# Pacing the Pool engine's row gathers in the first and third layers with waits on the preceding slot's gather semaphores

A Trainium2 kernel in raw Bass, reviewed for correctness before it was run.

## The reference

~~~python
import numpy as np
import jax
import jax.numpy as jnp
def _softmax(x, axis=-1):
    return jax.nn.softmax(x, axis=axis)
def _gelu(x):
    return jax.nn.gelu(x, approximate=True)
def _silu(x):
    return jax.nn.silu(x)
def _sigmoid(x):
    return jax.nn.sigmoid(x)
def _layernorm(x, axis=-1, eps=1e-05):
    m = jnp.mean(x, axis=axis, keepdims=True)
    v = jnp.var(x, axis=axis, keepdims=True)
    return (x - m) / jnp.sqrt(v + eps)
def _scatter_add(tgt, idx, src, axis=0):
    return tgt.at[idx].add(src)
def _segment_sum(src, seg, n):
    return jax.ops.segment_sum(src, seg, n)
kernel_name = 'mk_gnn_preln_d4_gnn_r8_e872c0'
def setup_inputs(seed: int=0):
    np.random.seed(seed)
    _w = jnp.asarray
    def _rec_inputs():
        import jax
        import jax.numpy as jnp
        _gk = jax.random.key(seed)
        x = -0.000202 + 1 * jax.random.normal(jax.random.fold_in(_gk, 1), (12500, 64), jnp.float32)
        src = jax.random.randint(jax.random.fold_in(_gk, 2), (400000,), 0, 12500, jnp.int32)
        dst = jax.random.randint(jax.random.fold_in(_gk, 3), (400000,), 0, 12500, jnp.int32)
        _o = jnp.argsort(dst, stable=True)
        src = src[_o]
        dst = dst[_o]
        edge_attr_32 = 0.000196303 + 1.00016 * jax.random.normal(jax.random.fold_in(_gk, 12), (400000, 32), jnp.float32)
        return (x, src, dst, edge_attr_32)
    x, src, dst, edge_attr_32 = _rec_inputs()
    def _L0_gnn_setup():
        import jax, jax.numpy as jnp
        import numpy as np
        N_NODES = 12500
        N_EDGES = 200000
        IN_CH = 64
        OUT_CH = 64
        key = jax.random.key(seed)
        ks = jax.random.split(key, 6)
        x = jax.random.normal(ks[0], (N_NODES, IN_CH), dtype=jnp.float32)
        edge_index = jax.random.randint(ks[1], (2, N_EDGES), 0, N_NODES, dtype=jnp.int64)
        W1 = jax.random.normal(ks[2], (2 * IN_CH, OUT_CH), dtype=jnp.float32) * (1.0 / np.sqrt(2 * IN_CH))
        b1 = jnp.zeros((OUT_CH,), dtype=jnp.float32)
        W2 = jax.random.normal(ks[3], (OUT_CH, OUT_CH), dtype=jnp.float32) * (1.0 / np.sqrt(OUT_CH))
        b2 = jnp.zeros((OUT_CH,), dtype=jnp.float32)
        return {'x': x, 'edge_index': edge_index, 'W1': W1, 'b1': b1, 'W2': W2, 'b2': b2}
    _L0_gnn_all = _L0_gnn_setup()
    _L0_gnn_in = {k: v for k, v in _L0_gnn_all.items() if k in ('W1', 'b1', 'W2', 'b2')}
    del _L0_gnn_all
    def _L1_gnn_setup():
        import jax, jax.numpy as jnp
        import numpy as np
        N_NODES = 12500
        N_EDGES = 200000
        IN_C, HID_C, OUT_C = (64, 128, 64)
        def _sage_conv(x, src, dst, W_l, b, W_r, num_nodes):
            msg = x[src]
            agg = jax.ops.segment_sum(msg, dst, num_segments=num_nodes)
            deg = jax.ops.segment_sum(jnp.ones((src.shape[0],), dtype=x.dtype), dst, num_segments=num_nodes)
            mean = agg / jnp.maximum(deg, 1.0)[:, None]
            return mean @ W_l + b + x @ W_r
        key = jax.random.key(seed)
        ks = jax.random.split(key, 6)
        x = jax.random.normal(ks[0], (N_NODES, IN_C), dtype=jnp.float32)
        edge_index = jax.random.randint(ks[1], (2, N_EDGES), 0, N_NODES, dtype=jnp.int64)
        W1_l = jax.random.normal(ks[2], (IN_C, HID_C), dtype=jnp.float32) / np.sqrt(IN_C)
        b1 = jnp.zeros((HID_C,), dtype=jnp.float32)
        W1_r = jax.random.normal(ks[3], (IN_C, HID_C), dtype=jnp.float32) / np.sqrt(IN_C)
        W2_l = jax.random.normal(ks[4], (HID_C, OUT_C), dtype=jnp.float32) / np.sqrt(HID_C)
        b2 = jnp.zeros((OUT_C,), dtype=jnp.float32)
        W2_r = jax.random.normal(ks[5], (HID_C, OUT_C), dtype=jnp.float32) / np.sqrt(HID_C)
        return {'x': x, 'edge_index': edge_index, 'W1_l': W1_l, 'b1': b1, 'W1_r': W1_r, 'W2_l': W2_l, 'b2': b2, 'W2_r': W2_r}
    _L1_gnn_all = _L1_gnn_setup()
    _L1_gnn_in = {k: v for k, v in _L1_gnn_all.items() if k in ('W1_l', 'b1', 'W1_r', 'W2_l', 'b2', 'W2_r')}
    del _L1_gnn_all
    def _L2_gnn_setup():
        import jax, jax.numpy as jnp
        import numpy as np
        N_NODES = 6250
        N_EDGES = 100000
        F_X = 64
        F_E = 32
        H = 128
        F_OUT = 64
        def scatter_mean(vals, idx, num_segments):
            s = jax.ops.segment_sum(vals, idx, num_segments=num_segments)
            cnt = jax.ops.segment_sum(jnp.ones((vals.shape[0],), dtype=vals.dtype), idx, num_segments=num_segments)
            return s / jnp.maximum(cnt, 1.0)[:, None]
        key = jax.random.key(seed)
        ks = jax.random.split(key, 12)
        x = jax.random.normal(ks[0], (N_NODES, F_X), dtype=jnp.float32)
        edge_index = jax.random.randint(ks[1], (2, N_EDGES), 0, N_NODES)
        edge_attr = jax.random.normal(ks[2], (N_EDGES, F_E), dtype=jnp.float32)
        def lin(k, fan_in, fan_out):
            kw, kb = jax.random.split(k)
            bound = 1.0 / np.sqrt(fan_in)
            W = jax.random.uniform(kw, (fan_in, fan_out), minval=-bound, maxval=bound, dtype=jnp.float32)
            b = jax.random.uniform(kb, (fan_out,), minval=-bound, maxval=bound, dtype=jnp.float32)
            return (W, b)
        W1, b1 = lin(ks[3], F_X + F_E, H)
        W2, b2 = lin(ks[4], H, F_OUT)
        W3, b3 = lin(ks[5], F_X + F_OUT, H)
        W4, b4 = lin(ks[6], H, F_OUT)
        return {'x': x, 'edge_index': edge_index, 'edge_attr': edge_attr, 'W1': W1, 'b1': b1, 'W2': W2, 'b2': b2, 'W3': W3, 'b3': b3, 'W4': W4, 'b4': b4}
    _L2_gnn_all = _L2_gnn_setup()
    _L2_gnn_in = {k: v for k, v in _L2_gnn_all.items() if k in ('W1', 'b1', 'W2', 'b2', 'W3', 'b3', 'W4', 'b4')}
    del _L2_gnn_all
    def _L3_gnn_setup():
        import jax, jax.numpy as jnp
        import numpy as np
        key = jax.random.key(seed)
        k1, k2, k3 = jax.random.split(key, 3)
        N, E, D = (12500, 156250, 64)
        feat = jax.random.normal(k1, (N, D), dtype=jnp.float32)
        src = jax.random.randint(k2, (E,), 0, N, dtype=jnp.int32)
        dst = jax.random.randint(k3, (E,), 0, N, dtype=jnp.int32)
        return {'feat': feat, 'src': src, 'dst': dst, 'n_nodes': N}
    _L3_gnn_all = _L3_gnn_setup()
    _L3_gnn_in = {k: v for k, v in _L3_gnn_all.items() if k in ()}
    del _L3_gnn_all
    return {'x': x, 'src': src, 'dst': dst, 'edge_attr_32': edge_attr_32, 'L0_gnn_W1': _L0_gnn_in['W1'], 'L0_gnn_b1': _L0_gnn_in['b1'], 'L0_gnn_W2': _L0_gnn_in['W2'], 'L0_gnn_b2': _L0_gnn_in['b2'], 'L1_gnn_W1_l': _L1_gnn_in['W1_l'], 'L1_gnn_b1': _L1_gnn_in['b1'], 'L1_gnn_W1_r': _L1_gnn_in['W1_r'], 'L1_gnn_W2_l': _L1_gnn_in['W2_l'], 'L1_gnn_b2': _L1_gnn_in['b2'], 'L1_gnn_W2_r': _L1_gnn_in['W2_r'], 'L2_gnn_W1': _L2_gnn_in['W1'], 'L2_gnn_b1': _L2_gnn_in['b1'], 'L2_gnn_W2': _L2_gnn_in['W2'], 'L2_gnn_b2': _L2_gnn_in['b2'], 'L2_gnn_W3': _L2_gnn_in['W3'], 'L2_gnn_b3': _L2_gnn_in['b3'], 'L2_gnn_W4': _L2_gnn_in['W4'], 'L2_gnn_b4': _L2_gnn_in['b4']}
def reference(x, src, dst, edge_attr_32, L0_gnn_W1, L0_gnn_b1, L0_gnn_W2, L0_gnn_b2, L1_gnn_W1_l, L1_gnn_b1, L1_gnn_W1_r, L1_gnn_W2_l, L1_gnn_b2, L1_gnn_W2_r, L2_gnn_W1, L2_gnn_b1, L2_gnn_W2, L2_gnn_b2, L2_gnn_W3, L2_gnn_b3, L2_gnn_W4, L2_gnn_b4):
    import jax
    import jax.numpy as jnp
    def _L0_gnn_ref(x, edge_index, W1, b1, W2, b2):
        import jax, jax.numpy as jnp
        import numpy as np
        N_NODES = 12500
        N_EDGES = 200000
        IN_CH = 64
        OUT_CH = 64
        src = edge_index[0]
        dst = edge_index[1]
        x_i = x[dst]
        x_j = x[src]
        edge_features = jnp.concatenate([x_i, x_j - x_i], axis=-1)
        h = jax.nn.relu(edge_features @ W1 + b1)
        edge_messages = h @ W2 + b2
        out = jax.ops.segment_max(edge_messages, dst, num_segments=x.shape[0])
        return jnp.where(jnp.isfinite(out), out, jnp.zeros_like(out))
    def _L1_gnn_ref(x, edge_index, W1_l, b1, W1_r, W2_l, b2, W2_r):
        import jax, jax.numpy as jnp
        import numpy as np
        N_NODES = 12500
        N_EDGES = 200000
        IN_C, HID_C, OUT_C = (64, 128, 64)
        def _sage_conv(x, src, dst, W_l, b, W_r, num_nodes):
            msg = x[src]
            agg = jax.ops.segment_sum(msg, dst, num_segments=num_nodes)
            deg = jax.ops.segment_sum(jnp.ones((src.shape[0],), dtype=x.dtype), dst, num_segments=num_nodes)
            mean = agg / jnp.maximum(deg, 1.0)[:, None]
            return mean @ W_l + b + x @ W_r
        src, dst = (edge_index[0], edge_index[1])
        n = x.shape[0]
        h = _sage_conv(x, src, dst, W1_l, b1, W1_r, n)
        h = jax.nn.relu(h)
        out = _sage_conv(h, src, dst, W2_l, b2, W2_r, n)
        return out
    def _L2_gnn_ref(x, edge_index, edge_attr, W1, b1, W2, b2, W3, b3, W4, b4):
        import jax, jax.numpy as jnp
        import numpy as np
        N_NODES = 6250
        N_EDGES = 100000
        F_X = 64
        F_E = 32
        H = 128
        F_OUT = 64
        def scatter_mean(vals, idx, num_segments):
            s = jax.ops.segment_sum(vals, idx, num_segments=num_segments)
            cnt = jax.ops.segment_sum(jnp.ones((vals.shape[0],), dtype=vals.dtype), idx, num_segments=num_segments)
            return s / jnp.maximum(cnt, 1.0)[:, None]
        row, col = (edge_index[0], edge_index[1])
        h = jnp.concatenate([x[row], edge_attr], axis=1)
        h = jax.nn.relu(h @ W1 + b1)
        h = h @ W2 + b2
        agg = scatter_mean(h, col, x.shape[0])
        g = jnp.concatenate([x, agg], axis=1)
        g = jax.nn.relu(g @ W3 + b3)
        return g @ W4 + b4
    def _L3_gnn_ref(feat, src, dst, n_nodes):
        import jax, jax.numpy as jnp
        import numpy as np
        messages = feat[src]
        out = jax.ops.segment_sum(messages, dst, num_segments=n_nodes)
        return out
    edge_index = jnp.stack([src, dst])
    h = jnp.maximum(_layernorm(x, axis=-1), 0.0)
    x = x + _L0_gnn_ref(h, edge_index, L0_gnn_W1, L0_gnn_b1, L0_gnn_W2, L0_gnn_b2)
    h = jnp.maximum(_layernorm(x, axis=-1), 0.0)
    x = x + _L1_gnn_ref(h, edge_index, L1_gnn_W1_l, L1_gnn_b1, L1_gnn_W1_r, L1_gnn_W2_l, L1_gnn_b2, L1_gnn_W2_r)
    h = jnp.maximum(_layernorm(x, axis=-1), 0.0)
    x = x + _L2_gnn_ref(h, edge_index, edge_attr_32, L2_gnn_W1, L2_gnn_b1, L2_gnn_W2, L2_gnn_b2, L2_gnn_W3, L2_gnn_b3, L2_gnn_W4, L2_gnn_b4)
    h = jnp.maximum(_layernorm(x, axis=-1), 0.0)
    x = x + _L3_gnn_ref(h, src, dst, 12500)
    return x
_drawn_inputs = setup_inputs
def setup_inputs(seed=0):
    import zlib
    import numpy as np
    out = dict(_drawn_inputs(seed))
    spreads = {'L0_gnn_b1': (0.0, 0.375),
     'L0_gnn_b2': (0.0, 0.1),
     'L1_gnn_b1': (0.0, 0.373),
     'L1_gnn_b2': (0.0, 0.1)}
    factors = {'edge_attr_32': 8.0,
     'L2_gnn_W1': 7.033,
     'L2_gnn_b1': 8.0,
     'L2_gnn_W2': 4.106,
     'L2_gnn_b2': 31.134,
     'L2_gnn_b3': 4.435,
     'L2_gnn_b4': 3.139}
    for name, (base, spread) in spreads.items():
        noise = np.random.default_rng([zlib.crc32(name.encode()), seed]).standard_normal(out[name].shape)
        drawn = base * np.exp(spread * noise) if base else spread * noise
        out[name] = jnp.asarray(drawn.astype(out[name].dtype))
    for name, factor in factors.items():
        out[name] = (out[name] * factor).astype(out[name].dtype)
    return out
~~~

## The kernel before

This version passed the check below.

Parts that the change does not touch are left out, as marked.

~~~python
import numpy as np
import concourse.bass as bass
from concourse import mybir
from contextlib import ExitStack
F32 = mybir.dt.float32
BF16 = mybir.dt.bfloat16
I32 = mybir.dt.int32
I16 = mybir.dt.int16
U8 = mybir.dt.uint8
F16 = mybir.dt.float16
ALU = mybir.AluOpType
ACT = mybir.ActivationFunctionType
AX = mybir.AxisListType.X
PART = 128
NODES, D = 12500, 64
EDGES, DE = 400000, 32
HID = 128
TILES = EDGES // PART
BLOCKS = -(-NODES // PART)
NODES_PAD = BLOCKS * PART
LAST_ROWS = NODES - (BLOCKS - 1) * PART
SLOT = 4
SLOTS = 4
UNROLL = SLOT * SLOTS
ITERS = -(-(TILES + BLOCKS - 1) // UNROLL)
STEPS = ITERS * UNROLL
SLOT_E = SLOT * PART
PAIRS_E = SLOT_E // 2
MAPPED = -(-STEPS // PART) * PART
MAP_CHUNKS = MAPPED // PART
STEP_COLS = MAPPED + UNROLL
CLERKS = 125
GRAINS = 16
PARTS_G = 15
CH = 7
CHUNKS = BLOCKS // CH
CH_N = CH * PART
BIG = 1.5e38
EPS = 1e-5
HALF_V = STEPS // 2
SEAM_FROM = STEPS - 3
SEAM_TO = 2
DEPTH = 2 * SLOTS
AHEAD = 6
SCAN_LAG = 9
GROUP = 2
SLOT_G = 8
HALF_G = SLOT_G // 2
GROUPS = (ITERS * SLOTS + SLOTS) * SLOT_G
GROUP_CHUNKS = -(-GROUPS // (2 * PART)) * 2
GROUP_COLS = 256
HOT = GROUP * BLOCKS
WIN_STEP = GRAINS
WINDOW = PART
WINDOWS = -(-(EDGES // WIN_STEP + 1) // 16) * 16
EDGES_PAD = (WINDOWS - 1) * WIN_STEP + WINDOW
NOWHERE = 1 << 14
REAL_CHUNKS = NODES_PAD // GROUP // PART
CODE = 4
NO_CODE = 500
BATCH = 4
MAP_BATCHES = -(-MAP_CHUNKS // BATCH)
GROUP_BATCHES = -(-REAL_CHUNKS // BATCH)
MAP_FIRST = 3 * BATCH
PER_CLERK = CHUNKS * PARTS_G
TILE_WORDS = 2 * PART + 1
ADJ_BLOCKS = ITERS * SLOTS * SLOT_G * GROUP // PART
HALF_B = BLOCKS // 2
ADJ_CUT = 25
MAP_COLS = 416
MAP_MMS = MAPPED // MAP_COLS
def gnn_kernel(nc, A, out):
    ctx = ExitStack()
    with ctx:
        def sb(name, shape, dt=F32, stack=ctx):
            return stack.enter_context(nc.sbuf_tensor(name, shape, dt))
        def dram(name, shape, dt=F32):
            return nc.dram_tensor(name, shape, dt).ap()
        ctx.enter_context(nc.allow_non_contiguous_dma(reason="a few single words for each partition"))
        sems = {}
        def S(name):
            if name not in sems:
                sems[name] = ctx.enter_context(nc.semaphore(name))
            return sems[name]
        adjacency = [dram(f"adjacency{k}", (ADJ_BLOCKS, PART, HALF_B * PART), BF16) for k in range(2)]
        step_rows = dram("step_rows", (2, MAPPED), I16)
        step_rel = dram("step_rel", (MAPPED, PART), I16)
# ... lines 88 to 91 left out
        z_table = dram("z_table", (NODES_PAD, D))
        r_table = dram("r_table", (NODES_PAD, HID))
        h3_table = dram("h3_table", (NODES_PAD, D))
        blocked = "(g p) f -> p g f"
# ... lines 96 to 99 left out
        ACC_WORDS = (BLOCKS + 1) * (D + 1)
        P_WORDS = max((BLOCKS + 1) * 3 * D, BLOCKS * 3 * (D + 1)) // 2
# ... lines 102 to 115 left out
        eps_t = sb("eps_t", [PART, 1])
        idx = sb("idx", [PART, DEPTH, SLOT], I32)
        ones_col = sb("ones_col", [PART, 1])[:, :]
        rows = sb("rows", [PART, SLOTS, SLOT, HID])
        w_pq = sb("w_pq", [D + 1, 2 * D])
        w_msg = sb("w_msg", [2 * D, 2 * D])
        b2_max = sb("b2_max", [PART, D])
        seam = sb("seam", [PART, BLOCKS])
        w1_cat = sb("w1_cat", [2 * D, HID])
        w2_cat = sb("w2_cat", [HID, 2 * D])
        b1_col = sb("b1_col", [HID, 1])
        b2_row = sb("b2_row", [PART, D])
        w_r = sb("w_r", [D + 1, HID])
        w_e = sb("w_e", [SLOT * DE, HID])
        w_agg = sb("w_agg", [HID, D])
        b_agg = sb("b_agg", [D + 1, D])
        w3_h = sb("w3_h", [D + 1, HID])
        w_fold = sb("w_fold", [HID, HID])
        w3_a = sb("w3_a", [D, HID])
        b3_col = sb("b3_col", [HID, 1])
        w4 = sb("w4", [HID, D])
        b4_row = sb("b4_row", [PART, D])
        def acc(width):
# ... lines 139 to 143 left out
        squares = big[:, 0:BLOCKS * D].rearrange("p (g f) -> p g f", f=D)
        rows0 = rows[:, :, :, :].rearrange("p s k f -> p (s k f)").rearrange("p (n k f) -> p n k f", n=DEPTH, f=D)
        ps = ctx.enter_context(nc.psum_tensor("ps", [PART, 8, 512], F32))
        def stage(make):
# ... lines 148 to 150 left out
        def code_bufs(a):
# ... lines 152 to 154 left out
            return dict(hot=codes[:, 0:GROUP_CHUNKS * PART], low=codes[:, GROUP_CHUNKS * PART:2 * GROUP_CHUNKS * PART],
                        got=got, near_i=a("near_i", [PART, ADJ_BLOCKS + 1], I32), near_cur=a("near_cur", [PART, 1], I32), near_got=a("near_got", [PART, GRAINS], I32), bad=a("bad", [PART, REAL_CHUNKS]), sum=a("bad_sum", [PART, 1]),
                        id=a("node_id", [PART, BLOCKS]), last=a("node_last", [PART, BLOCKS]), in_tile=a("node_in_tile", [PART, BLOCKS]),
                        own=a("node_own", [PART, BLOCKS]), last_i=a("node_last_i", [PART, BLOCKS], I32), slot=a("node_slot", [PART, BLOCKS], I32),
                        seam_i=a("seam_i", [PART, 4], I16), seam_m=a("seam_m", [PART, 1], BF16), seam_f=a("seam_f", [PART, 6]),
                        near=big[:, ACC_WORDS - ADJ_BLOCKS * GRAINS:ACC_WORDS].bitcast(I32).rearrange("p (g e) -> p g e", e=GRAINS),
                        test=big[:, 10 * PAIRS_E:10 * PAIRS_E + BLOCKS * GRAINS].rearrange("p (g e) -> p g e", e=GRAINS))
        def adj_bufs(a):
# ... lines 163 to 188 left out
        def l0_loop_bufs(a):
            pairs = lambda n, bufs: big[:, n * PAIRS_E:(n + bufs) * PAIRS_E].rearrange("p (b e) -> p b e", b=bufs)
            rel = a("rel_row", [PART, 2, 2, SLOT_E], I16)
            over = rel[:, :, :, :].rearrange("p b n e -> p (b n e)")[:, 0:2 * CH * D].bitcast(F32)
            return dict(rel=rel, mask=a("mask_row", [PART, DEPTH, PAIRS_E], BF16), over=over.rearrange("p (g f) -> p g f", f=D),
                        ohT=a("ohT", [PART, 2, SLOT_E], BF16), carry=a("carry", [PART, D]),
                        joined=pairs(0, 2), pre=pairs(2, 2), scan=pairs(4, 2), scanT=pairs(6, SLOTS))
        def sum_bufs(a):
            return dict(oh=a("oh_sum", [PART, SLOTS, SLOT, PART]))
        def l1_bufs(a):
            return dict(cat=a("cat1", [PART, CH, 2 * D]), catT=a("catT", [PART, CH_N]), h1T=a("h1T", [PART, CH_N]),
                        zst=a("zst", [PART, CH, D]), spare=a("zspare", [PART, CH, D]))
        rows_w = rows[:, :, :, :].rearrange("p s k f -> p (s k f)")
        PAIR = dict(cat=rows_w[:, 0:2 * PART].rearrange("p (b f) -> p b f", b=2), catT=rows_w[:, 2 * PART:4 * PART],
                    h1T=rows_w[:, 4 * PART:6 * PART], sums=rows_w[:, 6 * PART:6 * PART + 2 * (D + 1)].rearrange("p (b f) -> p b f", b=2),
                    inv=rows_w[:, 7 * PART + 16:7 * PART + 18],
                    spare=rows_w[:, 8 * PART:8 * PART + CH * D].rearrange("p (g f) -> p g f", f=D), z=squares)
        def l2_pre_bufs(a):
            return dict(hc=a("hc2", [PART, CH, D]), hT=a("hT2", [D + 1, CH_N]), rst=a("rst", [PART, CH, HID]))
        def l2_loop_bufs(a):
            return dict(oh=a("oh2", [PART, SLOTS, SLOT, PART]), ea=a("ea", [SLOT * DE, SLOTS, PART]),
                        act=a("act2", [PART, 2, SLOT, HID]))
        def l2_post_bufs(a):
            return dict(m=a("m2", [PART, 2, CH, HID]), hi=a("hi", [PART, 2, CH, D + 1]), mT=a("mT", [PART, CH_N]),
                        hT=a("hTi", [D + 1, CH_N]), gT=a("gT", [PART, CH_N]), squares=a("squares", [PART, CH, D]),
                        spare=a("pieces_spare", [PART, CH, D]), norm=a("norm", [PART, 2, 4, CH]))
        with ExitStack() as l0_stack:
            kept = lambda name, shape, dt=F32: sb(name, shape, dt, l0_stack)
            GRP = code_bufs(kept)
            MP, L0 = stage(lambda a: (prep_bufs(a), l0_bufs(a)))
            ADJ = adj_bufs(kept)
            L0E = stage(l0_loop_bufs)
        SUM, L1, L2R, RING = (stage(m) for m in (sum_bufs, l1_bufs, l2_pre_bufs, ring_bufs))
        L2E, L2P = stage(lambda a: (l2_loop_bufs(a), l2_post_bufs(a)))
        L3 = dict(sums=rows[:, 0, 0, :].rearrange("p (b f) -> p b f", b=2))
        def bad_groups(eng):
            eng.wait_ge(S("bad_known"), 1)
# ... lines 226 to 229 left out
        NORMS = ("l0", "l1a", "l2", "l3")
        DENSE = {"l1a": 0, "l1b": 1, "l3": 2}
# ... lines 232 to 238 left out
        def _(sp):
# ... lines 240 to 290 left out
            def node_rows(n, b):
                if not isinstance(n, int) or n >= SLOTS:
                    sp.wait_ge(S("l0_ohT"), n - 2)
                sp.dma_start(L0E["rel"][:, b, :, :].rearrange("p n e -> p (n e)"),
                             step_rel[bass.ds(n * SLOT, 2 * SLOT), :].rearrange("v e -> (v e)").unsqueeze(0)
                             .to_broadcast([PART, 2 * SLOT_E])).then_inc(S(f"l0_rel{b}"), 16)
            def mask_rows(g, q):
                if not isinstance(g, int) or g >= 2:
                    sp.wait_ge(S("l0_scan"), g * SLOTS - SLOTS)
                streams = step_mask[bass.ds(g * UNROLL, UNROLL), :].rearrange("(n h j) e -> h n j e", n=SLOTS, h=2)
# ... lines 301 to 309 left out
            def store_part(b, part):
                if part == 0:
                    sp.wait_ge(S("l0_evac"), b * 16 + 16)
                half, first = part // 2, (part % 2) * ADJ_CUT
                count = HALF_B - ADJ_CUT if first else ADJ_CUT
                sp.dma_start(adjacency[half][bass.ds(b, 1), :, first * PART:(first + count) * PART].rearrange("o p f -> (o p) f"),
                             adj_out[:, bass.ds(b % 2, 1), half * HALF_B + first:half * HALF_B + first + count, :]
# ... lines 317 to 321 left out
            def slot_ahead(b, s, stores=True):
                n = b * DEPTH + (AHEAD + s)
                place = AHEAD + s
                if s % 2 == 0 and (not isinstance(n, int) or n < ITERS * SLOTS + 2):
                    node_rows(n, place // 2 % 2)
                g = b * 2 + (1 + s // SLOTS)
                if s % SLOTS == 0 and (not isinstance(g, int) or g < ITERS):
                    mask_rows(g, (1 + s // SLOTS) % 2)
                if stores and s < 4:
                    store_part(b - 1, s)
                m = b * DEPTH + (place - SCAN_LAG)
                if s % 2 and (not isinstance(m, int) or 0 <= m < ITERS * SLOTS):
                    store_scan(m, b * (DEPTH // 2) + (place - SCAN_LAG) // 2, (place - SCAN_LAG) // 2 % 2)
            for s in range(DEPTH):
                slot_ahead(0, s, False)
            with sp.Fori(1, ADJ_BLOCKS - 1) as b:
                for s in range(DEPTH):
                    slot_ahead(b, s)
            for s in range(ITERS * SLOTS + SCAN_LAG - (ADJ_BLOCKS - 1) * DEPTH - AHEAD):
                slot_ahead(ADJ_BLOCKS - 1, s)
            for b in range(2):
                sp.wait_ge(S(f"scan_stored{b}"), 16 * ITERS)
# ... lines 344 to 346 left out
            for part in range(4):
                store_part(ADJ_BLOCKS - 1, part)
            sp.wait_ge(S("adj_stored"), 4 * 16 * ADJ_BLOCKS)
            sp.dma_start(x_sb[:, 0:BLOCKS - 1, :],
                         A["x"][0:(BLOCKS - 1) * PART, :].rearrange(blocked, p=PART)).then_inc(S("x_loaded"), 16)
# ... lines 352 to 356 left out
                    if not first:
                        sp.wait_ge(S("adj_used"), b * 2 + (used + k - 3))
                    sp.dma_start(RING["adj"][:, k, :, :].rearrange("p h j -> p (h j)"),
                                 adjacency[k % 2][bass.ds(b + k // 2, 1), :, :].rearrange("o p f -> (o p) f")
                                 ).then_inc(S(f"adj_half{k}"), 16)
                for k in range(4):
                    half(0, k, layer != "l1b")
                with sp.Fori(1, HALF_B) as i:
                    for k in range(4):
                        half(i * 2, k, False)
            bad = bad_groups(sp)
            sp.wait_ge(S("sum_nodes"), 1)
            with sp.If(bad == 0):
                adjacency_blocks("l1a")
                adjacency_blocks("l1b")
            with sp.Else():
                sp.dma_start(h1_table.rearrange(blocked, p=PART), h_sb[:, :, :]).then_inc(S("sum_table"), 16)
                with sp.Fori(0, CHUNKS) as c:
                    sp.wait_ge(S("z_staged"), c + 1)
                    sp.dma_start(z_table[bass.ds(c * CH_N, CH_N), :].rearrange(blocked, p=PART), L1["zst"][:, :, :]
                                 ).then_inc(S("z_stored"), 16)
                sp.wait_ge(S("z_stored"), 16 * CHUNKS)
            with sp.Fori(0, CHUNKS) as c:
                sp.wait_ge(S("r_staged"), c + 1)
                sp.dma_start(r_table[bass.ds(c * CH_N, CH_N), :].rearrange(blocked, p=PART), L2R["rst"][:, :, :]
                             ).then_inc(S("r_stored"), 16)
            sp.wait_ge(S("sum_nodes"), 3)
            with sp.If(bad == 0):
                adjacency_blocks("l3")
            with sp.Else():
                sp.dma_start(h3_table.rearrange(blocked, p=PART), h_sb[:, :, :]).then_inc(S("sum_table"), 16)
                finish(sp)
        @block.gpsimd
        def _(pool):
            nc.gpsimd.memset(x_sb[:, BLOCKS - 1, :], 0.0).then_inc(S("x_zeroed"), 1)
            nc.gpsimd.iota(iota_f[:, :], [[1, PART]], base=0, channel_multiplier=0,
                           allow_small_or_imprecise_dtypes=True).then_inc(S("iotas"), 1)
            nc.gpsimd.iota(iota_p[:, :], [[0, 1]], base=0, channel_multiplier=1,
                           allow_small_or_imprecise_dtypes=True).then_inc(S("iotas"), 1)
            nc.gpsimd.iota(iota_hot[:, :], [[CODE, BLOCKS], [1, GROUP]], base=0, channel_multiplier=0,
                           allow_small_or_imprecise_dtypes=True).then_inc(S("iotas"), 1)
            pool.wait_ge(S("map_idx"), 1)
            for c in range(MAP_CHUNKS):
                nc.gpsimd.indirect_dma_start(out=GRP["got"][:, c, :], out_offset=None, in_=A["tile_table"],
                                             in_offset=bass.IndirectOffsetOnAxis(MP["cur"][:, c:c + 1], 0)).then_inc(S("map_got"), 16)
            def gathers0():
                with pool.Fori(0, ADJ_BLOCKS) as b:
                    for s in range(DEPTH):
                        pool.wait_ge(S("l0_idx"), b * DEPTH + (s + 1))
                        pool.sem_inc(S("pool_begun"), 1)
                        if s == 0:
                            nc.gpsimd.indirect_dma_start(out=GRP["near_got"][:, :], out_offset=None, in_=A["dst"].rearrange("(t e) -> t e", e=GRAINS),
                                                         in_offset=bass.IndirectOffsetOnAxis(GRP["near_cur"][:, 0:1], 0)
                                                         ).then_inc(S("near_got"), 16)
                        for k in range(SLOT):
                            nc.gpsimd.indirect_dma_start(
                                out=rows0[:, s, k, :], out_offset=None, in_=q_table,
                                in_offset=bass.IndirectOffsetOnAxis(idx[:, s, k:k + 1], 0)).then_inc(S(f"l0_rows{s}"), 16)
            def gathers(layer, table, width, turn=0):
                ready = turn * (ITERS + 1) * SLOTS
                with pool.Fori(0, ITERS) as i:
                    for s in range(SLOTS):
                        pool.wait_ge(S(f"{layer}_idx"), i * SLOTS + (ready + s + 1))
                        pool.sem_inc(S("pool_begun"), 1)
                        for k in range(SLOT):
                            nc.gpsimd.indirect_dma_start(
                                out=rows[:, s, k, 0:width], out_offset=None, in_=table,
                                in_offset=bass.IndirectOffsetOnAxis(idx[:, s, k:k + 1], 0)).then_inc(S(f"{layer}_rows{s}"), 16)
            pool.wait_ge(S("l0_h"), CHUNKS)
            pool.wait_ge(S("group_idx"), 1)
            for t in range(GROUP_BATCHES):
                if t >= BATCH:
                    pool.wait_ge(S("group_rows"), t - BATCH + 1)
                for c in range(t * BATCH, min((t + 1) * BATCH, REAL_CHUNKS)):
                    nc.gpsimd.indirect_dma_start(out=MP["win"][:, c, :, :].rearrange("p k e -> p (k e)"), out_offset=None, in_=A["windows"],
                                                 in_offset=bass.IndirectOffsetOnAxis(MP["win_i"][:, c:c + 1], 0)
                                                 ).then_inc(S(f"group_got{t % BATCH}"), 16)
            for b in range(2):
                pool.wait_ge(S(f"q_stored{b}"), 16 * (CHUNKS // 2))
            gathers0()
            for b in range(2):
                pool.wait_ge(S(f"scan_stored{b}"), 16 * ITERS)
            pool.sem_inc(S("pool_begun"), 1)
            pool.wait_ge(S("last_rows"), 1)
            for c in range(CHUNKS):
                if c >= 2:
                    pool.wait_ge(S(f"l0_max{c % 2}"), c // 2 * (16 * CH))
                for g in range(c * CH, (c + 1) * CH):
                    nc.gpsimd.indirect_dma_start(out=acc(D)[:, g, :], out_offset=None,
                                                 in_=scan_table.rearrange("n p (k f) -> (n p k) f", f=D),
                                                 in_offset=bass.IndirectOffsetOnAxis(last_row[:, g:g + 1], 0)
                                                 ).then_inc(S(f"l0_max{c % 2}"), 16)
            bad = bad_groups(pool)
            with pool.If(bad > 0):
                pool.wait_ge(S("sum_table"), 16)
                gathers("sum", h1_table, D, DENSE["l1a"])
                pool.wait_ge(S("z_stored"), 16 * CHUNKS)
                gathers("sum", z_table, D, DENSE["l1b"])
            pool.wait_ge(S("r_stored"), 16 * CHUNKS)
            gathers("l2", r_table, HID)
            with pool.If(bad > 0):
                pool.wait_ge(S("sum_table"), 32)
                gathers("sum", h3_table, D, DENSE["l3"])
        @block.scalar
        def _(act):
            def indices(layer, i, s):
                nc.scalar.copy(idx[:, s, :], src_st[:, bass.ds(i * UNROLL + s * SLOT, SLOT)]).then_inc(S(f"{layer}_idx"), 1)
            def standard_deviation(layer):
                act.wait_ge(S("variance"), NORMS.index(layer) + 1)
                nc.scalar.activation(small[:, 2, :], small[:, 1, :], ACT.Sqrt, bias=eps_t[:, :],
                                     scale=1.0 / D).then_inc(S("deviation"), 1)
            act.wait_ge(S("w_zeroed"), 1)
            standard_deviation("l0")
            def q_chunk(c, b):
                act.wait_ge(S("l0_hT"), c + 1)
                nc.scalar.copy(L0["hT"][0:D, b, :], ps[0:D, 0:2, :].rearrange("p b f -> p (b f)")[:, 0:CH_N]).then_inc(S("l0_hT_out"), 1)
                act.wait_ge(S("l0_pq"), c + 1)
                if not isinstance(c, int):
                    act.wait_ge(S(f"q_stored{b}"), (c - b) * 8)
                nc.scalar.copy(L0["qst"][:, b, :, :], ps[:, 2 + 2 * b:4 + 2 * b, :].rearrange("p b (g f) -> p (b g) f", f=2 * D)[:, 0:CH, D:2 * D]
                               ).then_inc(S("q_staged"), 1)
            for b in range(2):
                q_chunk(b, b)
            with act.Fori(1, CHUNKS // 2) as i:
                for b in range(2):
                    q_chunk(i * 2 + b, b)
            act.wait_ge(S("map_got"), 16 * MAP_CHUNKS)
            for part in (slice(0, MAP_FIRST), slice(MAP_FIRST, MAP_CHUNKS)):
                sources = GRP["got"][:, part, 0:PART]
                nc.scalar.copy(sources.bitcast(F32), sources).then_inc(S("map_src"), 1)
            for t in range(MAP_BATCHES):
                act.wait_ge(S("map_turned"), t + 1)
                width = min(BATCH, MAP_CHUNKS - t * BATCH) * PART
                cols = slice(t * BATCH * PART, t * BATCH * PART + width)
                nc.scalar.copy(src_st[:, cols], ps[:, 2 * (t % 2), 0:width])
                nc.scalar.copy(rel_st[:, cols], ps[:, 2 * (t % 2) + 1, 0:width]).then_inc(S("map_done"), 1)
            for t in range(GROUP_BATCHES):
                act.wait_ge(S("group_turned"), t + 1)
                width = min(BATCH, REAL_CHUNKS - t * BATCH) * PART
                cols = slice(t * BATCH * PART, t * BATCH * PART + width)
                nc.scalar.copy(GRP["hot"][:, cols], ps[:, 4 + 2 * (t % 2), 0:width])
                nc.scalar.copy(GRP["low"][:, cols], ps[:, 5 + 2 * (t % 2), 0:width]).then_inc(S("group_done"), 1)
            def evac0(n, b, s, pair):
                act.wait_ge(S("l0_built"), n * 2 + pair + 1)
                at = s * (SLOT_G * GROUP) + pair * (HALF_G * GROUP)
# ... lines 502 to 504 left out
            def relu0(m, s):
                act.wait_ge(S("l0_preT"), m + 1)
                if not isinstance(m, int) or m >= 2:
                    act.wait_ge(S("l0_msg"), m - 1)
                nc.scalar.activation(L0E["pre"][:, s % 2, :], ps[:, 1, 0:PAIRS_E], ACT.Relu).then_inc(S("l0_relu"), 1)
            def turned0(m, s, done):
                act.wait_ge(S("l0_turn"), m + 1)
                if not isinstance(m, int) or m >= SLOTS:
                    act.wait_ge(S(f"scan_stored{s // 2 % 2}"), done * 16)
                nc.scalar.copy(L0E["scanT"][:, s % SLOTS, :], ps[:, 1, PAIRS_E:]).then_inc(S("l0_turned"), 1)
            def slot0(b, s):
# ... lines 516 to 520 left out
                evac0(n, b, s, 1)
                if not isinstance(n, int) or n >= 2:
                    turned0(n - 2, (s - 2) % SLOTS, b * 2 + (s - 2) // SLOTS)
            def indices0(b, s):
                if s == 0:
                    if not isinstance(b, int) or b:
                        act.wait_ge(S("near_got"), b * 16)
                        nc.scalar.copy(GRP["near"][:, bass.ds(b - 1, 1), :].rearrange("p o e -> p (o e)"), GRP["near_got"][:, :])
                    nc.scalar.copy(GRP["near_cur"][:, :], GRP["near_i"][:, bass.ds(b, 1)])
                nc.scalar.copy(idx[:, s, :], src_st[:, bass.ds(b * (DEPTH * SLOT) + s * SLOT, SLOT)]).then_inc(S("l0_idx"), 1)
            for s in range(DEPTH):
                indices0(0, s)
            for b in range(2):
                for s in range(2 * SLOTS):
                    slot0(b, s)
            with act.Fori(2, ADJ_BLOCKS) as b:
                act.wait_ge(S("adj_stored"), b * 64 - 64)
                for s in range(2 * SLOTS):
# ... lines 539 to 557 left out
            with act.Else():
# ... lines 559 to 571 left out
                sums("l1b")
            standard_deviation("l2")
            with act.Fori(0, CHUNKS) as c:
                act.wait_ge(S("l2_hT"), c + 1)
                nc.scalar.copy(L2R["hT"][0:D, :], ps[0:D, 0:2, :].rearrange("p b f -> p (b f)")[:, 0:CH_N]).then_inc(S("l2_hT_out"), 1)
                act.wait_ge(S("l2_r"), c + 1)
                nc.scalar.copy(L2R["rst"][:, :, :], ps[:, 2:4, :].rearrange("p b (g f) -> p (b g) f", f=HID)[:, 0:CH, :]
                               ).then_inc(S("r_staged"), 1)
                act.wait_ge(S("r_stored"), c * 16 + 16)
# ... lines 581 to 587 left out
            def relu2(n, s, i):
                act.wait_ge(S("l2_joined"), n + 1)
                joined = L2E["act"][:, s % 2, :, :].rearrange("p k f -> p (k f)")
                nc.scalar.activation(joined, joined, ACT.Relu).then_inc(S("l2_relu"), 1)
                indices("l2", i + 1, s)
            for s in range(SLOTS):
                indices("l2", 0, s)
            act.wait_ge(S("r_stored"), 16 * CHUNKS)
            for s in range(SLOTS):
# ... lines 597 to 633 left out
        def _(dve):
# ... lines 635 to 689 left out
            for m in range(MAP_MMS):
# ... lines 691 to 694 left out
                link(vec.tensor_scalar(block_row[:, cols], ps[0:1, 2 * (m % 2) + 1, 0:MAP_COLS], 1.0, float(BLOCKS),
                                       ALU.subtract, ALU.min))
                dve.sem_inc(S("steps_read"), 1)
            dve.sem_inc(S("steps_mapped"), 1)
            dve.wait_ge(S("block_summed"), 3)
            step_of = deg_inv
# ... lines 701 to 719 left out
            def normed(out_ap, g0, n):
                return vec.scalar_tensor_tensor(out_ap, h_sb[:, bass.ds(g0, n), :], 0.0,
                                                broadcast(small[:, 3, bass.ds(g0, n)], [PART, n, D]), ALU.max, ALU.mult)
            def clear(layer, width, turn=0):
                vec.memset(big[:, 0:(BLOCKS + 1) * width], 0.0).then_inc(S(f"{layer}_cleared"), 1)
                dve.wait_ge(S(f"{layer}_cleared"), turn + 1)
            def blocks_of(i, s):
                _, got = nc.values_load_multi_w_load_instructions(
# ... lines 728 to 750 left out
            def q_ahead(c, b):
                if not isinstance(c, int) or c >= 2:
                    dve.wait_ge(S("l0_hT"), c - 1)
                    dve.wait_ge(S("l0_hist"), c - 1)
# ... lines 755 to 783 left out
            link(vec.tensor_tensor_scan(MP["before"][:, 1:], MP["ones"][:, 0:BLOCKS], ps[:, 6, 0:BLOCKS], 0.0, ALU.mult, ALU.add))
            dve.sem_inc(S("grains_counted"), 1)
            dve.wait_ge(S("nodes_counted"), 1)
            link(vec.tensor_copy(MP["upto_node"][:, 1:], ps[:, 7, 0:BLOCKS]))
            dve.sem_inc(S("grains_counted"), 1)
            vec.tensor_scalar(GRP["near_i"][:, 0:BLOCKS], MP["upto_node"][:, 1:], 1.0, 0.0, ALU.subtract, ALU.max)
            dve.wait_ge(S("nodes_counted"), 2)
            vec.tensor_scalar(MP["win_i"][:, :], ps[:, 7, PART:PART + REAL_CHUNKS], 1.0, 0.0, ALU.subtract, ALU.max).then_inc(S("group_idx"), 1)
            dve.wait_ge(S("map_got"), 16 * MAP_CHUNKS)
            for part in (slice(0, MAP_FIRST), slice(MAP_FIRST, MAP_CHUNKS)):
# ... lines 794 to 796 left out
                link(vec.tensor_tensor(targets.bitcast(F32), targets, MP["blk"][:, part].unsqueeze(2).to_broadcast([PART, count, PART]),
                                       ALU.subtract))
                dve.sem_inc(S("map_rel"), 1)
                vec.tensor_copy(MP["rel16"][:, part, :], targets.bitcast(F32))
                link(vec.tensor_scalar(MP["mask16"][:, part, :], MP["mask16"][:, part, :], -2.0 * BIG, BIG, ALU.mult, ALU.add))
            dve.sem_inc(S("map_rows"), 1)
            for t in range(GROUP_BATCHES):
                count = min(BATCH, REAL_CHUNKS - t * BATCH)
# ... lines 805 to 814 left out
                link(vec.tensor_tensor(dst.bitcast(F32), sblk, node, ALU.add))
                dve.sem_inc(S("group_rows"), 1)
                if t == 1:
                    dve.wait_ge(S("folded"), 1)
                    link(vec.tensor_copy(MP["foldT"][:, :], ps[0:D, 0, 0:PART + D + 1]))
                    dve.sem_inc(S("fold_turned"), 1)
                if t == 2:
                    dve.wait_ge(S("folded"), 2)
                    vec.tensor_copy(w_fold[:, :], ps[:, 0, 0:HID])
                    link(vec.tensor_tensor(w3_h[:, :], w3_h[:, :], ps[0:D + 1, 0, HID:2 * HID], ALU.add))
            dve.wait_ge(S("map_done"), MAP_BATCHES)
            vec.memset(GRP["hot"][:, REAL_CHUNKS * PART:], NO_CODE)
# ... lines 827 to 833 left out
            def ohT0(n, s, i):
                dve.wait_ge(S(f"l0_rel{s // 2}"), i * 16 + 16)
                if not isinstance(n, int) or n >= 2:
                    dve.wait_ge(S("l0_pre"), n - 1)
                vec.tensor_scalar(L0E["ohT"][:, s % 2, :], L0E["rel"][:, s // 2, s % 2, :], iota_p[:, :], None, ALU.is_equal).then_inc(S("l0_ohT"), 1)
            def join0(n, s, b):
                dve.wait_ge(S(f"l0_rows{s}"), b * (16 * SLOT) + 16 * SLOT)
                dve.wait_ge(S("l0_pre"), n + 1)
                if not isinstance(n, int) or n >= 2:
                    dve.wait_ge(S("l0_preT"), n - 1)
                vec.tensor_tensor(L0E["joined"][:, s % 2, :].rearrange("p (j h f) -> p h j f", j=SLOT // 2, h=2),
                                  ps[:, 0, 0:SLOT * D].rearrange("p (h j f) -> p h j f", h=2, f=D),
                                  rows0[:, s, :, :].rearrange("p (h j) f -> p h j f", h=2), ALU.add).then_inc(S("l0_joined"), 1)
            def scan0(m, s, b):
                dve.wait_ge(S("l0_msg"), m + 1)
                dve.wait_ge(S(f"l0_mask{s // SLOTS}"), b * 32 + 32)
                if not isinstance(m, int) or m >= 2:
                    dve.wait_ge(S("l0_turn"), m - 1)
                if not isinstance(m, int) or m >= 1:
                    dve.wait_ge(S("l0_scan"), m)
                vec.tensor_tensor_scan(L0E["scan"][:, s % 2, :], L0E["mask"][:, s, :], ps[:, 2, 0:PAIRS_E],
                                       L0E["scan"][:, (s + 1) % 2, PAIRS_E - 1:PAIRS_E], ALU.min, ALU.max).then_inc(S("l0_scan"), 1)
            def one_hots0(b, s, one_hots, codes, at, width):
                groups = bass.ds(b * (DEPTH * SLOT_G) + (s + 1) * SLOT_G, SLOT_G)
                return vec.tensor_tensor(one_hots[:, (s + 1) % 2, :, :],
                                         ps[:, 3, at:at + width].unsqueeze(1).to_broadcast([PART, SLOT_G, width]),
                                         codes[:, groups].unsqueeze(2).to_broadcast([PART, SLOT_G, width]), ALU.is_equal)
            def low0(b, s):
                n1 = b * DEPTH + s + 1
                if not isinstance(n1, int) or n1 >= 2:
                    dve.wait_ge(S("l0_built"), n1 * 2 - 2)
                one_hots0(b, s, ADJ["oh_low"], GRP["low"], GROUP_COLS, PART)
            def hot0(b, s):
                one_hots0(b, s, ADJ["oh_hot"], GRP["hot"], 0, HOT).then_inc(S("l0_hot"), 1)
            def slot0(b, s):
                join0(b * DEPTH + s, s, b)
                ohT0(b * DEPTH + (s + 2), (s + 2) % SLOTS, b * 2 + (s + 2) // SLOTS)
                low0(b, s)
                m = b * DEPTH + (s - 1)
                if not isinstance(m, int) or m >= 0:
                    scan0(m, (s - 1) % DEPTH, b + (s - 1) // DEPTH)
                hot0(b, s)
            vec.tensor_copy(ps[:, 3, 0:HOT], iota_hot[:, :])
# ... lines 877 to 880 left out
            hot0(0, -1)
            for s in range(DEPTH):
                slot0(0, s)
            with dve.Fori(1, ADJ_BLOCKS - 1) as b:
                for s in range(DEPTH):
                    slot0(b, s)
            dve.wait_ge(S("l0_idx"), (ADJ_BLOCKS - 2) * DEPTH + 1)
            near, test, last = GRP["near"][:, 0:BLOCKS, :], GRP["test"], GRP["last"][:, :]
            ids = GRP["id"][:, :].unsqueeze(2).to_broadcast([PART, BLOCKS, GRAINS])
# ... lines 890 to 920 left out
            link(vec.tensor_scalar(seam[:, :], seam[:, :], 1.0, BIG, ALU.subtract, ALU.mult))
            with dve.Fori(ADJ_BLOCKS - 1, ADJ_BLOCKS) as b:
                for s in range(DEPTH):
                    slot0(b, s)
            scan0(ITERS * SLOTS - 1, DEPTH - 1, ADJ_BLOCKS - 1)
            dve.wait_ge(S("bad_total"), 1)
            link(vec.tensor_copy(bad_row[0:1, 0:1], ps[0:1, 0, 511:512]))
            dve.sem_inc(S("bad_known"), 1)
            dve.wait_ge(S("adj_stored"), 4 * 16 * ADJ_BLOCKS)
            vec.memset(x_sb[:, BLOCKS - 1, :], 0.0).then_inc(S("x_zeroed"), 1)
            dve.wait_ge(S("x_loaded"), 64)
# ... lines 932 to 984 left out
            pieces_of(D + 1, slice(0, BLOCKS), h_sb[:, :, :], squares, 0)
            link(vec.memset(rows[:, :, :, D:D + 1], 1.0))
            dve.sem_inc(S("sum_nodes"), 1)
            def node_pair(i):
                pair = bass.ds(i * 2, 2)
# ... lines 990 to 998 left out
                dve.wait_ge(S("l1_degree"), i * 2 + 1)
                dve.sem_inc(S("dve_begun"), 1)
                vec.reciprocal(PAIR["inv"], PAIR["inv"]).then_inc(S("l1_degree"), 1)
                dve.wait_ge(S("l1_degree"), i * 2 + 2)
# ... lines 1003 to 1136 left out
        def _(pe):
# ... lines 1138 to 1189 left out
            for t in range(MAP_BATCHES):
                pe.wait_ge(S("map_src"), 1 if t < MAP_FIRST // BATCH else 2)
                pe.wait_ge(S("map_rel"), 1 if t < MAP_FIRST // BATCH else 2)
                if t >= 2:
                    pe.wait_ge(S("map_done"), t - 1)
# ... lines 1195 to 1198 left out
            for t in range(GROUP_BATCHES):
# ... lines 1200 to 1212 left out
                if t == 1:
                    pe.wait_ge(S("fold_turned"), 1)
                    mm(ps[:, 0, 0:HID], MP["foldT"][:, 0:PART], w3_a[:, :], start=True, stop=True)
                    mm(ps[0:D + 1, 0, HID:2 * HID], MP["foldT"][:, PART:], w3_a[:, :], start=True, stop=True).then_inc(S("folded"), 1)
            pe.wait_ge(S("group_done"), GROUP_BATCHES)
            def blocks0(i, s):
# ... lines 1219 to 1290 left out
            def sums(layer, width):
                turn = DENSE[layer]
                with pe.Fori(0, ITERS) as i:
                    for s in range(SLOTS):
                        pe.wait_ge(S(f"sum_rows{s}"), i * (16 * SLOT) + 16 * SLOT * (turn * ITERS + 1))
                        pe.wait_ge(S("sum_oh"), i * SLOTS + (turn * (ITERS + 1) * SLOTS + s + 1))
                        for k in range(SLOT):
                            ins = mm(ps[:, s, k * width:(k + 1) * width], SUM["oh"][:, s, k, :], rows[:, s, k, 0:width],
# ... lines 1299 to 1444 left out
_INS = ["x", "dst", "L0_gnn_W1", "L0_gnn_b1", "L0_gnn_W2", "L0_gnn_b2", "L1_gnn_W1_l", "L1_gnn_b1", "L1_gnn_W1_r",
        "L1_gnn_W2_l", "L1_gnn_b2", "L1_gnn_W2_r", "L2_gnn_W1", "L2_gnn_b1", "L2_gnn_W2", "L2_gnn_b2", "L2_gnn_W3", "L2_gnn_b3",
        "L2_gnn_W4", "L2_gnn_b4"]
def kernel(**inputs):
# ... lines 1449 to 1464 left out
    aps = {name: nc.dram_tensor(name, a.shape, mybir.dt.from_np(a.dtype), kind="ExternalInput").ap()
           for name, a in arrays.items()}
    out = nc.dram_tensor("out", (NODES, D), F32, kind="ExternalOutput").ap()
# ... lines 1468 to 1471 left out
~~~

## The change

The Pool engine issues four indirect row gathers for each slot, and until now it ran ahead as far as the index buffers allowed. The change keeps only about four or five gathers outstanding. Before a slot's first and third gather, Pool waits until one, and then three, gathers' worth of increments from the previous slot have arrived. The first trip of each loop is peeled so that the very first slot has nothing to wait for, and the third layer gets its own `four2` body instead of the shared `gathers`.

~~~diff
--- before.py
+++ after.py
@@ -398,21 +398,31 @@
             pool.wait_ge(S("map_idx"), 1)
             for c in range(MAP_CHUNKS):
                 nc.gpsimd.indirect_dma_start(out=GRP["got"][:, c, :], out_offset=None, in_=A["tile_table"],
                                              in_offset=bass.IndirectOffsetOnAxis(MP["cur"][:, c:c + 1], 0)).then_inc(S("map_got"), 16)
+            def landed(name, turn, s, k, ring):
+                if not isinstance(turn, int) or s:
+                    pool.wait_ge(S(f"{name}{(s - 1) % ring}"), turn * (16 * SLOT) + (16 * (k + 1) - (0 if s else 16 * SLOT)))
             def gathers0():
-                with pool.Fori(0, ADJ_BLOCKS) as b:
+                def eight(b):
                     for s in range(DEPTH):
                         pool.wait_ge(S("l0_idx"), b * DEPTH + (s + 1))
+                        landed("l0_rows", b, s, 0, DEPTH)
                         pool.sem_inc(S("pool_begun"), 1)
                         if s == 0:
                             nc.gpsimd.indirect_dma_start(out=GRP["near_got"][:, :], out_offset=None, in_=A["dst"].rearrange("(t e) -> t e", e=GRAINS),
                                                          in_offset=bass.IndirectOffsetOnAxis(GRP["near_cur"][:, 0:1], 0)
                                                          ).then_inc(S("near_got"), 16)
                         for k in range(SLOT):
+                            if k == 2:
+                                landed("l0_rows", b, s, 2, DEPTH)
+                                pool.sem_inc(S("pool_begun"), 1)
                             nc.gpsimd.indirect_dma_start(
                                 out=rows0[:, s, k, :], out_offset=None, in_=q_table,
                                 in_offset=bass.IndirectOffsetOnAxis(idx[:, s, k:k + 1], 0)).then_inc(S(f"l0_rows{s}"), 16)
+                eight(0)
+                with pool.Fori(1, ADJ_BLOCKS) as b:
+                    eight(b)
             def gathers(layer, table, width, turn=0):
                 ready = turn * (ITERS + 1) * SLOTS
                 with pool.Fori(0, ITERS) as i:
                     for s in range(SLOTS):
@@ -452,9 +462,23 @@
                 gathers("sum", h1_table, D, DENSE["l1a"])
                 pool.wait_ge(S("z_stored"), 16 * CHUNKS)
                 gathers("sum", z_table, D, DENSE["l1b"])
             pool.wait_ge(S("r_stored"), 16 * CHUNKS)
-            gathers("l2", r_table, HID)
+            def four2(i):
+                for s in range(SLOTS):
+                    pool.wait_ge(S("l2_idx"), i * SLOTS + (s + 1))
+                    landed("l2_rows", i, s, 0, SLOTS)
+                    pool.sem_inc(S("pool_begun"), 1)
+                    for k in range(SLOT):
+                        if k == 2:
+                            landed("l2_rows", i, s, 2, SLOTS)
+                            pool.sem_inc(S("pool_begun"), 1)
+                        nc.gpsimd.indirect_dma_start(
+                            out=rows[:, s, k, :], out_offset=None, in_=r_table,
+                            in_offset=bass.IndirectOffsetOnAxis(idx[:, s, k:k + 1], 0)).then_inc(S(f"l2_rows{s}"), 16)
+            four2(0)
+            with pool.Fori(1, ITERS) as i:
+                four2(i)
             with pool.If(bad > 0):
                 pool.wait_ge(S("sum_table"), 32)
                 gathers("sum", h3_table, D, DENSE["l3"])
         @block.scalar
~~~

## The check

The check is the build for the chip, then a run in the instruction-level simulator with its race detector on. The run must end, and the outputs must be finite and agree with the reference within bounds. The ways it can end:

A. it passes
B. a data race: two accesses to the same memory (SBUF, PSUM or DRAM) that nothing orders, a PSUM bank conflict among them
C. a semaphore race: a wait that different increments can meet, or an increment or clear that is not ordered with a wait and can change what the wait sees
D. deadlock or hang: instructions wait on each other for ever, whether the build finds the cycle, the simulator stops, or the run times out
E. NaN or inf turns up in an output or on the way
F. wrong values: finite, but they differ from the reference by more than the check allows
G. a read of memory that was never written or still holds another tile's data, or an access out of bounds
H. the build refuses the kernel: no space, an operand or instruction that the hardware rules do not allow, or a check of the builder such as low-precision accumulation
I. the chip stops the program with an error

## The review, before the run

**Least trusted: the thresholds in `landed`.** The helper waits on `S(f"{name}{(s - 1) % ring}")` for `turn * 64 + 16 * (k + 1)`, less 64 when `s` is 0. The calls use k = 0 and k = 2, so the thresholds are 16 and 48 out of the 64 that one slot posts.

The earliest case is `eight(0)`:
- Slot 0 skips both waits, because `turn` is the int 0 and `s` is 0. Its four gathers go out back to back, each with `.then_inc(S("l0_rows0"), 16)`.
- Slot 1 then waits for `l0_rows0 >= 16` while nothing orders the completions of those four gathers.
- Sixty-four increments are outstanding and any sixteen can meet the wait: all of gather 0, all of gather 3, or four from each.
- The later wait for 48 has the same ambiguity, since any one of the four may be the missing one.

The same pattern repeats in every slot of all 101 trips of layer 0 and all 202 trips of `four2`. Pacing inside the previous slot does not cure it. The wait before its k = 2 gather looks at the slot before that, so its own k = 0 and k = 1 may still be in flight when k = 2 and k = 3 are issued.

The Trainium skill's DMA page says the sixteen increments of one transfer come from independently finishing engines, and that transfers in flight on one semaphore can fill each other's count. Issuing everything from the Pool queue does not order completions.

The surrounding code avoids this shape, on the same queue:
- The `l0_max{c % 2}` gathers use two semaphores and wait for `c // 2 * (16 * CH)`, all earlier increments, before issuing more.
- `group_got{t % BATCH}` rotates four semaphores and waits for `group_rows` before using one again.
- `map_got` is awaited only at its total, although its consumers work in two parts.
- DVE's `join0` waits for the full `b * 64 + 64`.

The new waits are the only ones in the lines shown that stop inside a group of outstanding transfers.

One argument for passing remains. The waits only throttle and no data is read on their strength. A detector that reports memory races alone, or treats this queue's completions as FIFO, would accept them.

**Checked and found safe**
- Deadlock: each new wait looks at gathers that Pool has already issued, and those need nothing further from Pool. For s = 0 the value is `(b - 1) * 64 + 16` or `+ 48` on slot 7, filled by the previous trip.
- First trips: `Fori(1, ...)` follows `eight(0)` and `four2(0)`. Trip counts stay at 101 and 202, and no wait value is negative at run time.
- Full totals: each `l0_rows{s}` still gets 64 a trip, so the consumers' thresholds hold. `near_got` still gets 16 a trip.
- Index readiness: `four2` waits for `i * SLOTS + (s + 1)`, the same as `gathers` with turn 0.
- Row reuse: `rows0[:, s, k, :]` and `rows[:, s, k, :]` are still guarded by the index semaphores. HID is the full row width, so dropping `0:width` changes nothing.
- Data: tables, offsets, destinations and dtypes are unchanged, so values and NaN behaviour should be too.
- `pool_begun` gets about twice as many increments in these two loops, roughly 3,200. `l2_rows` already counts to 12,928, and no wait on `pool_begun` is visible.
- Build: no new buffer or semaphore, only one peeled body per loop.

Chances: A 0.23, B 0.02, C 0.70, D 0.02, E 0.00, F 0.01, G 0.00, H 0.02, I 0.00.

Forecast: C

## The result

The version failed with a semaphore race.

~~~text
SemaphoreRace: Pool (I-811) waits for semaphore $155 l0_rows0 >= 16, which can be met by Pool (I-798) (incremented it to 16) and also by Pool (I-808) (incremented it to 64): on hardware the wait may pass after either.
~~~

## Why

**The fault.** These lines of `landed` set the threshold:

`pool.wait_ge(S(f"{name}{(s - 1) % ring}"), turn * (16 * SLOT) + (16 * (k + 1) - (0 if s else 16 * SLOT)))`

It is called with k = 0 and k = 2. For a slot other than 0 the wait stops at 16 and then at 48 past the earlier trips' total, while the previous slot posts 64 through four gathers on one semaphore.

**How the message comes about.** The refused wait is `l0_rows0 >= 16`. In `eight(0)` that is slot 1's first `landed`: turn 0, s = 1, k = 0, so 0 + 16.

Before it, slot 0 has issued four gathers, each with `.then_inc(S(f"l0_rows{s}"), 16)`. Slot 0 waits for nothing on `l0_rows`, because `turn` is the int 0 and `s` is 0. No line orders the four completions against each other.

Before I-811 in code order, only these four raise `l0_rows0`: 16, 32, 48, 64. In the run I-798 brought the count to 16 and I-808 brought it to 64, so they took the first and the last step. Had I-808 finished first, it would have made the 16 itself. The wait then says that some gather's worth of increments has arrived, not which gather. The message names two of the four candidates.

The 48 has the same defect, since any of the four may be the missing one. The waits in the peeled loops and in `four2` are built alike. The tool reported only the first, so whether it would refuse each of the others is inferred.

**What has nothing to do with it.** Peeling the first trip, the second `pool.sem_inc(S("pool_begun"), 1)`, writing `four2` out and dropping `0:width` are not what the message objects to, though the named wait lies in the peeled body. Each semaphore still receives 64 a trip, so `join0`'s full-total threshold still fits.

**Repair.** None is shown. The smallest that the evidence supports is to wait only for whole totals (not run):
- Let `landed` wait on `(s - 1) % ring` for `turn * (16 * SLOT) + (16 * SLOT if s else 0)`, once before the slot's first gather.
- Delete both `if k == 2` blocks.

Slot 1 then waits for 64, which only all four gathers together can supply, whatever their order. The semaphore's next increments come from Pool itself, in the next trip, after that wait. `join0` waits in this form on the same semaphores in the version that passed. This cures the ambiguity rather than hiding it.

The price is that at most four row gathers are outstanding and no row gather overlaps across a slot boundary. Waiting for the whole of slot s - 2 would allow eight (not run). Pacing in pairs could use one semaphore per pair, with the consumers waiting on both (not run).

**Not settled.** Nothing shows whether a later fault lies behind this one, nor whether the pacing would save any time.

## On a chip

The ambiguity is real on a chip: the skill's DMA page says completions are not ordered by issue and that transfers in flight on one semaphore can fill each other's count. In the code shown the wait only paces Pool, and `join0` still waits for the full 64, so the likely effect is looser pacing rather than wrong values. No chip run is shown, and the readers of `pool_begun` are not visible.

## The review in hindsight

The forecast was right, and for the cause the tool gave. The deciding step was to set the threshold against the number of transfers outstanding: "Sixty-four increments are outstanding and any sixteen can meet the wait". That is the wait the tool named, slot 1's first, on `l0_rows0`.

Comparing with other waits on the same queue's gathers helped too. Pool's own wait on `l0_max{c % 2}` and DVE's in `join0` stop at whole totals, and that version passed.

The argument for passing, that the waits guard no data, was rightly left as a minority chance: the checker objected although no data read depends on the wait. The 0.23 given to it also allowed for a detector that takes this queue as FIFO, and the message rules that out for these gathers.

One sentence went further than the print allows. "The new waits are the only ones in the lines shown that stop inside a group of outstanding transfers" was not worked through for `act.wait_ge(S("adj_stored"), b * 64 - 64)`, whose storing side is partly left out. The forecast did not rest on it.

## What to carry to other kernels

When a wait is added on a DMA semaphore, count the increments that may be in flight when it runs. If the threshold is less than everything issued so far on that semaphore, and nothing orders the later transfers after the ones it should count, different transfers can meet it, even when all were issued from one queue. A wait that only throttles is held to the same rule as one that guards data. To pace inside a group, give each part its own semaphore and wait for that part's whole total, and check that no later transfer on that semaphore can be issued before the wait has passed.
